# A change to a kernel

A Trainium2 kernel in raw Bass. Each change is traced through the code before it is run; then its result is given, and at the end why.

## The inputs

From the reference program:

~~~python
kernel_name = 'mk_adj_resnorm_d1_adj_r2_a3c173'
_drawn_inputs = setup_inputs
def setup_inputs(seed: int=0):
    np.random.seed(seed)
    _w = jnp.asarray
    def _rec_inputs():
        import jax
        import jax.numpy as jnp
        _gk = jax.random.key(seed)
        x = -0.006082 + 1.001 * jax.random.normal(jax.random.fold_in(_gk, 1), (128, 128, 64), jnp.float32)
        _a = jax.random.bernoulli(jax.random.fold_in(_gk, 2), 0.125, (128, 128, 128))
        _a = jnp.logical_or(_a, jnp.swapaxes(_a, -1, -2))
        _a = jnp.logical_or(_a, jnp.eye(128, dtype=bool))
        _af = _a.astype(jnp.float32)
        _af = _af * jax.random.uniform(jax.random.fold_in(_gk, 3), (128, 128, 128), jnp.float32, 0.05, 4.42607)
        adj = _af
        return (x, adj)
    x, adj = _rec_inputs()
    def _L0_gnn_setup():
        import jax, jax.numpy as jnp
        import numpy as np
        key = jax.random.key(seed)
        ks = jax.random.split(key, 6)
        B, N, F, H, O = (2, 256, 64, 192, 64)
        x = jax.random.normal(ks[0], (B, N, F), dtype=jnp.float32)
        adj = jax.random.normal(ks[1], (B, N, N), dtype=jnp.float32)
        W1 = jax.random.normal(ks[2], (2 * F, H), dtype=jnp.float32) * (1.0 / np.sqrt(2 * F))
        b1 = jax.random.normal(ks[3], (H,), dtype=jnp.float32) * 0.02
        W2 = jax.random.normal(ks[4], (H, O), dtype=jnp.float32) * (1.0 / np.sqrt(H))
        b2 = jax.random.normal(ks[5], (O,), dtype=jnp.float32) * 0.02
        return {'x': x, 'adj': adj, 'W1': W1, 'b1': b1, 'W2': W2, 'b2': b2}
    _L0_gnn_all = _L0_gnn_setup()
    _L0_gnn_in = {k: v for k, v in _L0_gnn_all.items() if k in ('W1', 'b1', 'W2', 'b2')}
    del _L0_gnn_all
    return {'x': x, 'adj': adj, 'L0_gnn_W1': _L0_gnn_in['W1'], 'L0_gnn_b1': _L0_gnn_in['b1'], 'L0_gnn_W2': _L0_gnn_in['W2'], 'L0_gnn_b2': _L0_gnn_in['b2']}
def setup_inputs(seed=0):
    import zlib
    import numpy as np
    out = dict(_drawn_inputs(seed))
    spreads = {}
    factors = {'L0_gnn_b1': 3.864}
    for name, (base, spread) in spreads.items():
        noise = np.random.default_rng([zlib.crc32(name.encode()), seed]).standard_normal(out[name].shape)
        drawn = base * np.exp(spread * noise) if base else spread * noise
        out[name] = jnp.asarray(drawn.astype(out[name].dtype))
    for name, factor in factors.items():
        out[name] = (out[name] * factor).astype(out[name].dtype)
    return out
~~~

## The kernel

This version passes the check below.

~~~python
from contextlib import ExitStack
import concourse.bass as bass
from concourse import mybir
F32 = mybir.dt.float32
F32R = mybir.dt.float32r
BF16 = mybir.dt.bfloat16
I32 = mybir.dt.int32
ALU = mybir.AluOpType
ACT = mybir.ActivationFunctionType
AX = mybir.AxisListType
def wait(engine, semaphore, count):
    if not isinstance(count, int) or count > 0:
        engine.wait_ge(semaphore, count)
def gnn_layer(nc, x, adj, W1, b1, W2, b2, out):
    B, N, F = x.shape
    H = W1.shape[1]
    O = W2.shape[1]
    P = 128
    assert N == P and W1.shape[0] == 2 * F and O == F and B % 2 == 0 and P < H <= P + F
    H2 = H - P
    PER_BANK = 2
    BANKS = 3
    CS = PER_BANK * BANKS
    C = 8
    SLOTS = C * CS
    OC = -(-(N - SLOTS) // CS)
    EPS = 1e-5
    with ExitStack() as ctx:
        def sb(name, shape, dt):
            return ctx.enter_context(nc.sbuf_tensor(name, shape, dt))
        def psum(name, shape, dt):
            return ctx.enter_context(nc.psum_tensor(name, shape, dt))
        def sem(name):
            return ctx.enter_context(nc.semaphore(name))
        ident = sb("ident", [P, P], F32)
        ident_r = sb("ident_r", [P, P], F32R)
        below = sb("below", [P, P], F32)
        below_r = sb("below_r", [P, P], F32R)
        slot_no = sb("slot_no", [P, SLOTS, P], BF16)
        w1a = sb("w1a", [F, H], F32)
        w1b = sb("w1b", [F, H], F32)
        w_uv = sb("w_uv", [F + 1, 2 * H], F32)
        w2_top = sb("w2_top", [P, O], F32)
        w2_low = sb("w2_low", [H2 + 1, O], F32)
        eps = sb("eps", [P, 1], F32)
        adj_in = sb("adj_in", [P, 2, N], F32)
        x_in = sb("x_in", [P, 2, F], F32)
        x_res = sb("x_res", [P, 2, F], F32)
        mask_t = sb("mask_t", [P, N], F32R)
        slot = sb("slot", [P, 2, N], BF16)
        max_deg = sb("max_deg", [1, 2], I32)
        x_t = sb("x_t", [F + 1, N], F32)
        uv = sb("uv", [P, 2 * H], F32)
        uv_r = [sb(f"uv_r{q}", [P, 2, 2 * H + 2], F32R) for q in range(2)]
        relu_u = sb("relu_u", [P, H], F32)
        abs_u = sb("abs_u", [P, 2, H], F32)
        pick_b = sb("pick_b", [P, C, CS * N], BF16)
        pick = [sb(f"pick{q}", [P, C, CS * N], F32R) for q in range(2)]
        part = sb("part", [P, C, H], F32)
        linear0 = sb("linear0", [P, H], F32)
        linear = sb("linear", [P, H], F32)
        acc = [sb(f"acc{q}", [P, H + 1], F32) for q in range(2)]
        over = sb("over", [P, H], F32)
        h_t = sb("h_t", [P, 2 * N], F32)
        z = sb("z", [P, F], F32)
        scrap0 = sb("scrap0", [P, F], F32)
        scrap1 = sb("scrap1", [P, F], F32)
        neg_mean = sb("neg_mean", [P, 1], F32)
        sq_sum = sb("sq_sum", [P, 1], F32)
        std = sb("std", [P, 1], F32)
        rstd = sb("rstd", [P, 1], F32)
        shift = sb("shift", [P, 1], F32)
        y = sb("y", [P, 2, F], F32)
        D = [psum(f"D{i}", [P, BANKS, 512], F32) for i in range(2)]
        pa = psum("pa", [P, 512], F32)
        pv = psum("pv", [P, 512], F32)
        s_w = sem("s_w")
        pool_const = sem("pool_const")
        const = sem("const")
        adj_in_s = [sem("adj_in_s0"), sem("adj_in_s1")]
        x_in_s = [sem("x_in_s0"), sem("x_in_s1")]
        x_res_s = [sem("x_res_s0"), sem("x_res_s1")]
        out_s = [sem("out_s0"), sem("out_s1")]
        adj_t_ready = sem("adj_t_ready")
        x_t_ready = sem("x_t_ready")
        rank_ready = sem("rank_ready")
        uv_ready = sem("uv_ready")
        mv_ready = sem("mv_ready")
        h_t_ready = sem("h_t_ready")
        y_ready = sem("y_ready")
        D_ready = sem("D_ready")
        mask_done = sem("mask_done")
        slot_done = sem("slot_done")
        picked = sem("picked")
        part_done = sem("part_done")
        deg_done = sem("deg_done")
        linear0_done = sem("linear0_done")
        linear_done = sem("linear_done")
        z_done = sem("z_done")
        rstd_done = sem("rstd_done")
        x_t_done = sem("x_t_done")
        uv_done = sem("uv_done")
        high_done = sem("high_done")
        abs_done = sem("abs_done")
        pick_done = sem("pick_done")
        h_t_done = sem("h_t_done")
        mean_done = sem("mean_done")
        sq_done = sem("sq_done")
        std_done = sem("std_done")
        shift_done = sem("shift_done")
        norm_done = sem("norm_done")
        low_done = sem("low_done")
        acc_done = sem("acc_done")
        o_pick = sem("o_pick")
        o_D = sem("o_D")
        o_step = sem("o_step")
        o_acc = sem("o_acc")
        def in_pairs(engine, graph, last=1):
            graph(0, 0)
            graph(1, 1)
            with engine.Fori(1, B // 2 - last) as i:
                graph(2 * i, 0)
                graph(2 * i + 1, 1)
            for b in range(B - 2 * last, B):
                graph(b, b % 2)
        def landed(b, q):
            return 8 * (b - q) + 16
        block = ctx.enter_context(nc.Block())
        @block.sync
        def _(sp):
            sp.dma_start(w1a[:], W1[0:F]).then_inc(s_w, 16)
            sp.dma_start(w1b[:], W1[F:2 * F]).then_inc(s_w, 16)
            sp.dma_start(w_uv[F:F + 1, 0:H], b1.rearrange("(a h) -> a h", a=1)).then_inc(s_w, 16)
            sp.dma_start(w2_top[:], W2[0:P]).then_inc(s_w, 16)
            sp.dma_start(w2_low[0:H2], W2[P:H]).then_inc(s_w, 16)
            sp.dma_start(w2_low[H2:H2 + 1], b2.rearrange("(a o) -> a o", a=1)).then_inc(s_w, 16)
            def load(b, q):
                wait(sp, adj_t_ready, b - 1)
                sp.dma_start(adj_in[:, q], adj[b]).then_inc(adj_in_s[q], 16)
                wait(sp, x_t_ready, b - 1)
                sp.dma_start(x_in[:, q], x[b]).then_inc(x_in_s[q], 16)
            def load_residual(b, q):
                wait(sp, z_done, b - 1)
                sp.dma_start(x_res[:, q], x[b]).then_inc(x_res_s[q], 16)
            def store(b, q):
                sp.wait_ge(norm_done, b + 1)
                sp.dma_start(out[b], y[:, q]).then_inc(out_s[q], 16)
            load(0, 0)
            load(1, 1)
            load_residual(0, 0)
            load(2, 0)
            def graph(b, q):
                if not isinstance(b, int) or b + 3 < B:
                    load(b + 3, 1 - q)
                if not isinstance(b, int) or b + 1 < B:
                    load_residual(b + 1, 1 - q)
                if not isinstance(b, int) or b > 0:
                    store(b - 1, 1 - q)
            in_pairs(sp, graph, last=2)
            store(B - 1, 1)
            for q in range(2):
                sp.wait_ge(out_s[q], 8 * B)
        @block.gpsimd
        def _(pool):
            nc.gpsimd.memset(ident[:], 0.0).then_inc(pool_const, 1)
            nc.gpsimd.memset(below[:], 1.0).then_inc(pool_const, 1)
            nc.gpsimd.memset(eps[:], EPS).then_inc(pool_const, 1)
            for q in range(2):
                nc.gpsimd.memset(uv_r[q][:, :, 2 * H:2 * H + 2].bitcast(F32), 0.0).then_inc(pool_const, 1)
            pool.wait_ge(pool_const, 5)
            for q in range(2):
                nc.gpsimd.memset(uv_r[q][:, 0, 2 * H:2 * H + 1].bitcast(F32), 1.0).then_inc(pool_const, 1)
            nc.gpsimd.affine_select(out=ident[:], in_=ident[:], compare_op=ALU.not_equal, fill=1.0, base=0,
                                    pattern=[[-1, P]], channel_multiplier=1).then_inc(pool_const, 1)
            nc.gpsimd.affine_select(out=below[:], in_=below[:], compare_op=ALU.is_ge, fill=0.0, base=0,
                                    pattern=[[-1, P]], channel_multiplier=1).then_inc(pool_const, 1)
            nc.gpsimd.iota(slot_no[:], [[1, SLOTS], [0, P]], base=1, channel_multiplier=0,
                           allow_small_or_imprecise_dtypes=True).then_inc(pool_const, 1)
            def low(b, q):
                pool.wait_ge(high_done, b + 1)
                nc.gpsimd.tensor_tensor(uv_r[q][:, 1, 0:2 * H], uv[:], uv_r[q][:, 0, 0:2 * H].bitcast(F32),
                                        ALU.subtract).then_inc(low_done, 1)
            def add_part(b, q, c):
                pool.wait_ge(part_done, C * b + c + 1)
                if c == 0:
                    pool.wait_ge(linear_done, b + 1)
                    wait(pool, h_t_ready, b - 1)
                    so_far = linear[:]
                else:
                    pool.wait_ge(acc_done, C * b + c)
                    so_far = acc[q][:, 0:H]
                nc.gpsimd.tensor_tensor(acc[q][:, 0:H], so_far, part[:, c], ALU.add).then_inc(acc_done, 1)
            low(0, 0)
            def graph(b, q):
                add_part(b, q, 0)
                add_part(b, q, 1)
                if not isinstance(b, int) or b + 1 < B:
                    low(b + 1, 1 - q)
                for c in range(2, C):
                    add_part(b, q, c)
            in_pairs(pool, graph)
        @block.scalar
        def _(act):
            def copy_x_t(b):
                act.wait_ge(x_t_ready, b + 1)
                wait(act, uv_ready, b)
                nc.scalar.activation(x_t[0:F, :], pa[0:F, 0:N], ACT.Copy).then_inc(x_t_done, 1)
            def copy_uv(b, q):
                act.wait_ge(uv_ready, b + 1)
                wait(act, low_done, b)
                wait(act, abs_done, b)
                nc.scalar.activation(uv[:], pa[:, 0:2 * H], ACT.Copy).then_inc(uv_done, 1)
                act.wait_ge(uv_done, b + 1)
                wait(act, D_ready, C * (b - 1) + 1)
                nc.scalar.activation(uv_r[q][:, 0, 0:2 * H], uv[:], ACT.Copy).then_inc(high_done, 1)
                wait(act, linear_done, b)
                nc.scalar.activation(relu_u[:], uv[:, 0:H], ACT.Relu)
                wait(act, part_done, C * (b - 1) + 1)
                nc.scalar.activation(abs_u[:, q], uv[:, 0:H], ACT.Abs).then_inc(abs_done, 1)
            def convert(b, q, c):
                act.wait_ge(picked, C * b + c + 1)
                nc.scalar.activation(pick[q][:, c], pick_b[:, c], ACT.Copy).then_inc(pick_done, 1)
            def copy_h_t(b):
                act.wait_ge(h_t_ready, b + 1)
                wait(act, y_ready, b)
                nc.scalar.activation(h_t[:, 0:N], pa[:, 0:N], ACT.Copy)
                nc.scalar.activation(h_t[0:H2 + 1, N:2 * N], pa[0:H2 + 1, N:2 * N], ACT.Copy).then_inc(h_t_done, 1)
            def moments(b):
                act.wait_ge(z_done, b + 1)
                nc.scalar.activation(scrap0[:], z[:], ACT.Copy, scale=-1.0 / F,
                                     accum_out=neg_mean[:]).then_inc(mean_done, 1)
                act.wait_ge(mean_done, b + 1)
                nc.scalar.activation(scrap1[:], z[:], ACT.Square, bias=neg_mean[:],
                                     accum_out=sq_sum[:]).then_inc(sq_done, 1)
                act.wait_ge(sq_done, b + 1)
                nc.scalar.activation(std[:], sq_sum[:], ACT.Sqrt, bias=eps[:], scale=1.0 / F).then_inc(std_done, 1)
            def normalise(b, q):
                act.wait_ge(rstd_done, b + 1)
                nc.scalar.activation(shift[:], neg_mean[:], ACT.Copy, scale=rstd[:]).then_inc(shift_done, 1)
                act.wait_ge(shift_done, b + 1)
                wait(act, out_s[q], landed(b, q) - 16)
                nc.scalar.activation(y[:, q], z[:], ACT.Identity, bias=shift[:],
                                     scale=rstd[:]).then_inc(norm_done, 1)
            act.wait_ge(pool_const, 10)
            copy_x_t(0)
            copy_uv(0, 0)
            for c in range(C):
                convert(0, 0, c)
            def graph(b, q):
                more = not isinstance(b, int) or b + 1 < B
                before = not isinstance(b, int) or b > 0
                if more:
                    copy_x_t(b + 1)
                    copy_uv(b + 1, 1 - q)
                if before:
                    copy_h_t(b - 1)
                if more:
                    for c in range(4):
                        convert(b + 1, 1 - q, c)
                if before:
                    moments(b - 1)
                if more:
                    for c in range(4, 6):
                        convert(b + 1, 1 - q, c)
                if before:
                    normalise(b - 1, 1 - q)
                if more:
                    for c in range(6, C):
                        convert(b + 1, 1 - q, c)
            in_pairs(act, graph)
            copy_h_t(B - 1)
            moments(B - 1)
            normalise(B - 1, 1)
        @block.vector
        def _(dve):
            dve.wait_ge(pool_const, 10)
            nc.vector.tensor_copy(ident_r[:], ident[:])
            nc.vector.tensor_copy(below_r[:], below[:])
            nc.vector.memset(x_t[F:F + 1, :], 1.0)
            nc.vector.memset(w_uv[F:F + 1, H:2 * H], 0.0)
            dve.wait_ge(s_w, 96)
            nc.vector.tensor_tensor(w_uv[0:F, 0:H], w1a[:], w1b[:], ALU.add)
            nc.vector.tensor_scalar(w_uv[0:F, H:2 * H], w1b[:], -1.0, None, ALU.mult)
            nc.vector.tensor_scalar(w2_top[:], w2_top[:], 0.5, None, ALU.mult)
            nc.vector.tensor_scalar(w2_low[:], w2_low[:], 0.5, None, ALU.mult).then_inc(const, 1)
            def make_mask(b):
                dve.wait_ge(adj_t_ready, b + 1)
                wait(dve, mv_ready, b)
                nc.vector.tensor_scalar(mask_t[:], pv[:, 0:N], 0.0, None, ALU.is_gt).then_inc(mask_done, 1)
            def number_slots(b, q):
                dve.wait_ge(rank_ready, b + 1)
                dve.wait_ge(mask_done, b + 1)
                nc.vector.tensor_tensor(slot[:, q], pv[:, 0:N], mask_t[:].bitcast(F32), ALU.mult)
                nc.vector.tensor_reduce(max_deg[0:1, q:q + 1], pv[0:1, 0:N], AX.X, ALU.max).then_inc(slot_done, 1)
            def pick_slots(b, q, c):
                dve.wait_ge(slot_done, b + 1)
                wait(dve, pick_done, C * (b - 1) + c + 1)
                nc.vector.tensor_tensor(pick_b[:, c].rearrange("p (s j) -> p s j", s=CS),
                                        slot[:, q].unsqueeze(1).to_broadcast([P, CS, N]),
                                        slot_no[:, CS * c:CS * c + CS], ALU.is_equal).then_inc(picked, 1)
            def linear_part(b, q):
                dve.wait_ge(mv_ready, b + 1)
                wait(dve, h_t_ready, b - 1)
                nc.vector.tensor_scalar(acc[q][:, H:H + 1], pv[:, H:H + 1], 2.0, None, ALU.mult).then_inc(deg_done, 1)
                dve.wait_ge(abs_done, b + 1)
                nc.vector.scalar_tensor_tensor(out=linear0[:], in0=abs_u[:, q], scalar=-float(SLOTS),
                                               in1=pv[:, 0:H], op0=ALU.mult, op1=ALU.add).then_inc(linear0_done, 1)
                dve.wait_ge(deg_done, b + 1)
                dve.wait_ge(linear0_done, b + 1)
                wait(dve, acc_done, C * (b - 1) + 1)
                nc.vector.scalar_tensor_tensor(out=linear[:], in0=relu_u[:], scalar=acc[q][:, H:H + 1],
                                               in1=linear0[:], op0=ALU.mult, op1=ALU.add).then_inc(linear_done, 1)
            def sum_abs(c, to):
                d = D[c % 2][:, :, 0:PER_BANK * H].rearrange("p b (s h) -> p h b s", s=PER_BANK)
                return nc.vector.tensor_reduce(to, d, AX.XY, ALU.add, apply_absolute_value=True)
            def sum_chunk(b, c):
                dve.wait_ge(D_ready, C * b + c + 1)
                wait(dve, acc_done, C * (b - 1) + c + 1)
                sum_abs(c, part[:, c]).then_inc(part_done, 1)
            def residual(b, q):
                dve.wait_ge(y_ready, b + 1)
                dve.wait_ge(x_res_s[q], landed(b, q))
                wait(dve, norm_done, b)
                nc.vector.tensor_tensor(z[:], pv[:, 0:F], x_res[:, q], ALU.add).then_inc(z_done, 1)
            def invert(b):
                dve.wait_ge(std_done, b + 1)
                nc.vector.reciprocal(rstd[:], std[:]).then_inc(rstd_done, 1)
            def overflow(b, q):
                most = nc.vector.value_load(max_deg[0:1, q:q + 1], min_val=0, max_val=N)
                with nc.vector.If(most > SLOTS):
                    dve.wait_ge(acc_done, C * (b + 1))
                    nc.vector.tensor_scalar(slot[:, q], slot[:, q], -float(SLOTS), None, ALU.add).then_inc(o_step, 1)
                    nc.vector.scalar_tensor_tensor(out=acc[q][:, 0:H], in0=abs_u[:, q], scalar=-float(OC * CS),
                                                   in1=acc[q][:, 0:H], op0=ALU.mult, op1=ALU.add).then_inc(o_acc, 1)
                    with dve.Fori(0, OC) as o:
                        dve.wait_ge(o_step, (OC + 1) * b + o + 1)
                        nc.vector.tensor_tensor(pick[q][:, 0].rearrange("p (s j) -> p s j", s=CS),
                                                slot[:, q].unsqueeze(1).to_broadcast([P, CS, N]),
                                                slot_no[:, 0:CS], ALU.is_equal).then_inc(o_pick, 1)
                        dve.wait_ge(o_D, OC * b + o + 1)
                        nc.vector.tensor_scalar(slot[:, q], slot[:, q], -float(CS), None, ALU.add).then_inc(o_step, 1)
                        sum_abs(0, over[:]).then_inc(o_acc, 1)
                        dve.wait_ge(o_acc, (2 * OC + 1) * b + 2 * o + 2)
                        nc.vector.tensor_tensor(acc[q][:, 0:H], acc[q][:, 0:H], over[:], ALU.add).then_inc(o_acc, 1)
                with nc.vector.Else():
                    nc.vector.sem_inc(o_step, OC + 1)
                    nc.vector.sem_inc(o_pick, OC)
                    nc.vector.sem_inc(o_acc, 2 * OC + 1)
            make_mask(0)
            number_slots(0, 0)
            for c in range(C):
                pick_slots(0, 0, c)
            linear_part(0, 0)
            def graph(b, q):
                more = not isinstance(b, int) or b + 1 < B
                before = not isinstance(b, int) or b > 0
                sum_chunk(b, 0)
                if more:
                    make_mask(b + 1)
                sum_chunk(b, 1)
                if more:
                    number_slots(b + 1, 1 - q)
                sum_chunk(b, 2)
                if more:
                    pick_slots(b + 1, 1 - q, 0)
                sum_chunk(b, 3)
                if more:
                    pick_slots(b + 1, 1 - q, 1)
                    pick_slots(b + 1, 1 - q, 2)
                sum_chunk(b, 4)
                if more:
                    linear_part(b + 1, 1 - q)
                    pick_slots(b + 1, 1 - q, 3)
                sum_chunk(b, 5)
                if before:
                    residual(b - 1, 1 - q)
                if more:
                    pick_slots(b + 1, 1 - q, 4)
                sum_chunk(b, 6)
                if more:
                    pick_slots(b + 1, 1 - q, 5)
                    pick_slots(b + 1, 1 - q, 6)
                if before:
                    invert(b - 1)
                sum_chunk(b, 7)
                if more:
                    pick_slots(b + 1, 1 - q, 7)
                overflow(b, q)
            in_pairs(dve, graph)
            residual(B - 1, 1)
            invert(B - 1)
        @block.tensor
        def _(pe):
            def transposes(b, q):
                if isinstance(b, int) and b < 3:
                    wait(pe, linear_done, b)
                    wait(pe, uv_done, b)
                wait(pe, z_done, b - 2)
                wait(pe, h_t_done, b - 2)
                pe.wait_ge(adj_in_s[q], landed(b, q))
                pe.wait_ge(x_in_s[q], landed(b, q))
                pe.transpose(pv[:, 0:N], adj_in[:, q], ident[:]).then_inc(adj_t_ready, 1)
                pe.transpose(pa[0:F, 0:N], x_in[:, q], ident[:]).then_inc(x_t_ready, 1)
            def count_neighbours(b):
                pe.wait_ge(mask_done, b + 1)
                pe.matmul(pv[:, 0:N], below_r[:], mask_t[:], start=True, stop=True).then_inc(rank_ready, 1)
            def project(b):
                pe.wait_ge(x_t_done, b + 1)
                pe.matmul(pa[:, 0:2 * H], x_t[:], w_uv[:], start=True, stop=True).then_inc(uv_ready, 1)
            def mask_times_v(b, q):
                pe.wait_ge(slot_done, b + 1)
                pe.wait_ge(high_done, b + 1)
                pe.wait_ge(low_done, b + 1)
                pe.matmul(pv[:, 0:H + 2], mask_t[:], uv_r[q][:, 0, H:2 * H + 2], start=True, stop=False)
                pe.matmul(pv[:, 0:H + 2], mask_t[:], uv_r[q][:, 1, H:2 * H + 2], start=False,
                          stop=True).then_inc(mv_ready, 1)
            def transpose_sum(b, q):
                pe.wait_ge(acc_done, C * (b + 1))
                wait(pe, uv_done, min(b + 3, B) if isinstance(b, int) else b + 3)
                pe.transpose(pa[:, 0:N], acc[q][:, 0:P], ident[:])
                pe.transpose(pa[0:H2 + 1, N:2 * N], acc[q][:, P:H + 1], ident[:]).then_inc(h_t_ready, 1)
            def project_back(b):
                pe.wait_ge(h_t_done, b + 1)
                wait(pe, linear_done, min(b + 3, B) if isinstance(b, int) else b + 3)
                pe.matmul(pv[:, 0:O], h_t[:, 0:N], w2_top[:], start=True, stop=False)
                pe.matmul(pv[:, 0:O], h_t[0:H2 + 1, N:2 * N], w2_low[:], start=False,
                          stop=True).then_inc(y_ready, 1)
            def differences(q, c, chunk):
                d = D[c % 2]
                for k in range(BANKS):
                    for part_no in range(2):
                        u = uv_r[q][:, part_no, 0:H].unsqueeze(1).to_broadcast([P, PER_BANK, H])
                        pe.matmul(d[:, k, 0:PER_BANK * H].rearrange("p (s h) -> p s h", s=PER_BANK),
                                  ident_r[:], u, start=part_no == 0, stop=False)
                for k in range(BANKS):
                    for s in range(PER_BANK):
                        one_hot = chunk[:, (PER_BANK * k + s) * N:(PER_BANK * k + s + 1) * N]
                        for part_no in range(2):
                            last = pe.matmul(d[:, k, s * H:s * H + H], one_hot, uv_r[q][:, part_no, H:2 * H],
                                             start=False, stop=s == PER_BANK - 1 and part_no == 1)
                return last
            def chunk(b, q, c):
                wait(pe, part_done, C * b + c - 1)
                pe.wait_ge(pick_done, C * b + c + 1)
                differences(q, c, pick[q][:, c]).then_inc(D_ready, 1)
            def overflow(b, q):
                most = nc.tensor.value_load(max_deg[0:1, q:q + 1], min_val=0, max_val=N)
                with nc.tensor.If(most > SLOTS):
                    with pe.Fori(0, OC) as o:
                        pe.wait_ge(o_pick, OC * b + o + 1)
                        differences(q, 0, pick[q][:, 0]).then_inc(o_D, 1)
                    pe.wait_ge(o_acc, (2 * OC + 1) * (b + 1))
                with nc.tensor.Else():
                    nc.tensor.sem_inc(o_D, OC)
            pe.wait_ge(const, 1)
            transposes(0, 0)
            count_neighbours(0)
            project(0)
            mask_times_v(0, 0)
            def graph(b, q):
                more = not isinstance(b, int) or b + 1 < B
                before = not isinstance(b, int) or b > 0
                chunk(b, q, 0)
                if more:
                    transposes(b + 1, 1 - q)
                chunk(b, q, 1)
                if more:
                    count_neighbours(b + 1)
                    project(b + 1)
                chunk(b, q, 2)
                if before:
                    transpose_sum(b - 1, 1 - q)
                chunk(b, q, 3)
                if more:
                    mask_times_v(b + 1, 1 - q)
                chunk(b, q, 4)
                if before:
                    project_back(b - 1)
                for c in range(5, C):
                    chunk(b, q, c)
                overflow(b, q)
            in_pairs(pe, graph)
            transpose_sum(B - 1, 1)
            project_back(B - 1)
_INS = ['x', 'adj', 'L0_gnn_W1', 'L0_gnn_b1', 'L0_gnn_W2', 'L0_gnn_b2']
_OUTS = [((128, 128, 64), 'float32')]
def kernel(**inputs):
    import numpy as _np
    import concourse.bacc as _bacc
    from concourse import mybir as _mybir
    from concourse.bass_utils import run_bass_kernel_spmd as _run
    nc = _bacc.Bacc("TRN2", target_bir_lowering=False, num_devices=1)
    arrays, args = {}, []
    for name in _INS:
        a = _np.ascontiguousarray(inputs[name])
        arrays[f"in_{name}_dram"] = a
        args.append(nc.dram_tensor(f"in_{name}_dram", a.shape, _mybir.dt.from_np(a.dtype), kind="ExternalInput").ap())
    for i, (shape, dtype) in enumerate(_OUTS):
        dt = _mybir.dt.from_np(_np.dtype(dtype))
        args.append(nc.dram_tensor(f"out_{i}_dram", shape, dt, kind="ExternalOutput").ap())
    gnn_layer(nc, *args)
    r = _run(nc, [arrays], core_ids=[0])
    got = tuple(r.results[0][f"out_{i}_dram"] for i in range(len(_OUTS)))
    return got[0]
~~~

## The check

Each version is built for the chip and then run in the instruction-level simulator with its race detector on. The run must end, and the outputs must be finite and agree with the reference within bounds. A version can fail by a data race, a semaphore race, a deadlock, NaN or inf, wrong values, a read of memory that it has not written, or a refusal by the build. The simulator fills memory that was never written with NaN and refuses most reads of bytes that still belong to an earlier tile.

## Change 1, to the kernel above

~~~diff
--- before.py
+++ after.py
@@ -21,9 +21,9 @@
     PER_BANK = 2
     BANKS = 3
     CS = PER_BANK * BANKS
-    C = 8
+    C = 7
     SLOTS = C * CS
-    OC = -(-(N - SLOTS) // CS)
+    OC = -(-(N - SLOTS - CS) // CS)
     EPS = 1e-5
     with ExitStack() as ctx:
         def sb(name, shape, dt):
@@ -36,7 +36,7 @@
         ident_r = sb("ident_r", [P, P], F32R)
         below = sb("below", [P, P], F32)
         below_r = sb("below_r", [P, P], F32R)
-        slot_no = sb("slot_no", [P, SLOTS, P], BF16)
+        slot_no = sb("slot_no", [P, SLOTS + CS, P], BF16)
         w1a = sb("w1a", [F, H], F32)
         w1b = sb("w1b", [F, H], F32)
         w_uv = sb("w_uv", [F + 1, 2 * H], F32)
@@ -54,9 +54,10 @@
         uv_r = [sb(f"uv_r{q}", [P, 2, 2 * H + 2], F32R) for q in range(2)]
         relu_u = sb("relu_u", [P, H], F32)
         abs_u = sb("abs_u", [P, 2, H], F32)
-        pick_b = sb("pick_b", [P, C, CS * N], BF16)
-        pick = [sb(f"pick{q}", [P, C, CS * N], F32R) for q in range(2)]
+        pick_b = sb("pick_b", [P, C + 1, CS * N], BF16)
+        pick = [sb(f"pick{q}", [P, C + 1, CS * N], F32R) for q in range(2)]
         part = sb("part", [P, C, H], F32)
+        part_x = sb("part_x", [P, H], F32)
         linear0 = sb("linear0", [P, H], F32)
         linear = sb("linear", [P, H], F32)
         acc = [sb(f"acc{q}", [P, H + 1], F32) for q in range(2)]
@@ -111,6 +112,10 @@
         norm_done = sem("norm_done")
         low_done = sem("low_done")
         acc_done = sem("acc_done")
+        x_D_ready = sem("x_D_ready")
+        x_part_done = sem("x_part_done")
+        x_less = sem("x_less")
+        x_acc_done = sem("x_acc_done")
         o_pick = sem("o_pick")
         o_D = sem("o_D")
         o_step = sem("o_step")
@@ -152,11 +157,12 @@
             def graph(b, q):
                 if not isinstance(b, int) or b + 3 < B:
                     load(b + 3, 1 - q)
+                if not isinstance(b, int) or b > 1:
+                    store(b - 2, q)
                 if not isinstance(b, int) or b + 1 < B:
                     load_residual(b + 1, 1 - q)
-                if not isinstance(b, int) or b > 0:
-                    store(b - 1, 1 - q)
             in_pairs(sp, graph, last=2)
+            store(B - 2, 0)
             store(B - 1, 1)
             for q in range(2):
                 sp.wait_ge(out_s[q], 8 * B)
@@ -174,7 +180,7 @@
                                     pattern=[[-1, P]], channel_multiplier=1).then_inc(pool_const, 1)
             nc.gpsimd.affine_select(out=below[:], in_=below[:], compare_op=ALU.is_ge, fill=0.0, base=0,
                                     pattern=[[-1, P]], channel_multiplier=1).then_inc(pool_const, 1)
-            nc.gpsimd.iota(slot_no[:], [[1, SLOTS], [0, P]], base=1, channel_multiplier=0,
+            nc.gpsimd.iota(slot_no[:], [[1, SLOTS + CS], [0, P]], base=1, channel_multiplier=0,
                            allow_small_or_imprecise_dtypes=True).then_inc(pool_const, 1)
             def low(b, q):
                 pool.wait_ge(high_done, b + 1)
@@ -190,6 +196,18 @@
                     pool.wait_ge(acc_done, C * b + c)
                     so_far = acc[q][:, 0:H]
                 nc.gpsimd.tensor_tensor(acc[q][:, 0:H], so_far, part[:, c], ALU.add).then_inc(acc_done, 1)
+            def add_extra(b, q):
+                most = nc.gpsimd.value_load(max_deg[0:1, q:q + 1], min_val=0, max_val=N)
+                with nc.gpsimd.If(most > SLOTS):
+                    pool.wait_ge(acc_done, C * (b + 1))
+                    nc.gpsimd.tensor_tensor(acc[q][:, 0:H], acc[q][:, 0:H], abs_u[:, q],
+                                            ALU.subtract).then_inc(x_less, 1)
+                    pool.wait_ge(x_less, b + 1)
+                    pool.wait_ge(x_part_done, b + 1)
+                    nc.gpsimd.tensor_tensor(acc[q][:, 0:H], acc[q][:, 0:H], part_x[:], ALU.add).then_inc(x_acc_done, 1)
+                with nc.gpsimd.Else():
+                    nc.gpsimd.sem_inc(x_less, 1)
+                    nc.gpsimd.sem_inc(x_acc_done, 1)
             low(0, 0)
             def graph(b, q):
                 add_part(b, q, 0)
@@ -198,6 +216,7 @@
                     low(b + 1, 1 - q)
                 for c in range(2, C):
                     add_part(b, q, c)
+                add_extra(b, q)
             in_pairs(pool, graph)
         @block.scalar
         def _(act):
@@ -216,9 +235,10 @@
                 wait(act, linear_done, b)
                 nc.scalar.activation(relu_u[:], uv[:, 0:H], ACT.Relu)
                 wait(act, part_done, C * (b - 1) + 1)
-                nc.scalar.activation(abs_u[:, q], uv[:, 0:H], ACT.Abs).then_inc(abs_done, 1)
+                wait(act, x_acc_done, b - 1)
+                nc.scalar.activation(abs_u[:, q], uv[:, 0:H], ACT.Abs, scale=float(CS)).then_inc(abs_done, 1)
             def convert(b, q, c):
-                act.wait_ge(picked, C * b + c + 1)
+                act.wait_ge(picked, (C + 1) * b + c + 1)
                 nc.scalar.activation(pick[q][:, c], pick_b[:, c], ACT.Copy).then_inc(pick_done, 1)
             def copy_h_t(b):
                 act.wait_ge(h_t_ready, b + 1)
@@ -244,30 +264,27 @@
             act.wait_ge(pool_const, 10)
             copy_x_t(0)
             copy_uv(0, 0)
-            for c in range(C):
+            for c in range(C + 1):
                 convert(0, 0, c)
             def graph(b, q):
                 more = not isinstance(b, int) or b + 1 < B
-                before = not isinstance(b, int) or b > 0
                 if more:
                     copy_x_t(b + 1)
                     copy_uv(b + 1, 1 - q)
-                if before:
+                if not isinstance(b, int) or b > 0:
                     copy_h_t(b - 1)
                 if more:
-                    for c in range(4):
+                    for c in range(3):
                         convert(b + 1, 1 - q, c)
-                if before:
-                    moments(b - 1)
-                if more:
-                    for c in range(4, 6):
-                        convert(b + 1, 1 - q, c)
-                if before:
-                    normalise(b - 1, 1 - q)
-                if more:
-                    for c in range(6, C):
+                if not isinstance(b, int) or b > 1:
+                    moments(b - 2)
+                    normalise(b - 2, q)
+                if more:
+                    for c in range(3, C + 1):
                         convert(b + 1, 1 - q, c)
             in_pairs(act, graph)
+            moments(B - 2)
+            normalise(B - 2, 0)
             copy_h_t(B - 1)
             moments(B - 1)
             normalise(B - 1, 1)
@@ -291,10 +308,11 @@
                 dve.wait_ge(rank_ready, b + 1)
                 dve.wait_ge(mask_done, b + 1)
                 nc.vector.tensor_tensor(slot[:, q], pv[:, 0:N], mask_t[:].bitcast(F32), ALU.mult)
+                wait(dve, x_acc_done, b - 1)
                 nc.vector.tensor_reduce(max_deg[0:1, q:q + 1], pv[0:1, 0:N], AX.X, ALU.max).then_inc(slot_done, 1)
             def pick_slots(b, q, c):
                 dve.wait_ge(slot_done, b + 1)
-                wait(dve, pick_done, C * (b - 1) + c + 1)
+                wait(dve, pick_done, (C + 1) * (b - 1) + c + 1)
                 nc.vector.tensor_tensor(pick_b[:, c].rearrange("p (s j) -> p s j", s=CS),
                                         slot[:, q].unsqueeze(1).to_broadcast([P, CS, N]),
                                         slot_no[:, CS * c:CS * c + CS], ALU.is_equal).then_inc(picked, 1)
@@ -303,7 +321,7 @@
                 wait(dve, h_t_ready, b - 1)
                 nc.vector.tensor_scalar(acc[q][:, H:H + 1], pv[:, H:H + 1], 2.0, None, ALU.mult).then_inc(deg_done, 1)
                 dve.wait_ge(abs_done, b + 1)
-                nc.vector.scalar_tensor_tensor(out=linear0[:], in0=abs_u[:, q], scalar=-float(SLOTS),
+                nc.vector.scalar_tensor_tensor(out=linear0[:], in0=abs_u[:, q], scalar=-float(C),
                                                in1=pv[:, 0:H], op0=ALU.mult, op1=ALU.add).then_inc(linear0_done, 1)
                 dve.wait_ge(deg_done, b + 1)
                 dve.wait_ge(linear0_done, b + 1)
@@ -325,68 +343,85 @@
             def invert(b):
                 dve.wait_ge(std_done, b + 1)
                 nc.vector.reciprocal(rstd[:], std[:]).then_inc(rstd_done, 1)
-            def overflow(b, q):
+            def spill(b, q, o):
+                dve.wait_ge(o_step, (OC + 1) * b + o + 1)
+                nc.vector.tensor_tensor(pick[q][:, 0].rearrange("p (s j) -> p s j", s=CS),
+                                        slot[:, q].unsqueeze(1).to_broadcast([P, CS, N]),
+                                        slot_no[:, 0:CS], ALU.is_equal).then_inc(o_pick, 1)
+                wait(dve, o_acc, 3 * (OC * b + o))
+                nc.vector.tensor_tensor(acc[q][:, 0:H], acc[q][:, 0:H], abs_u[:, q], ALU.subtract).then_inc(o_acc, 1)
+                dve.wait_ge(o_D, OC * b + o + 1)
+                nc.vector.tensor_scalar(slot[:, q], slot[:, q], -float(CS), None, ALU.add).then_inc(o_step, 1)
+                sum_abs(0, over[:]).then_inc(o_acc, 1)
+                dve.wait_ge(o_acc, 3 * (OC * b + o) + 2)
+                nc.vector.tensor_tensor(acc[q][:, 0:H], acc[q][:, 0:H], over[:], ALU.add).then_inc(o_acc, 1)
+            def beyond(b, q):
                 most = nc.vector.value_load(max_deg[0:1, q:q + 1], min_val=0, max_val=N)
                 with nc.vector.If(most > SLOTS):
-                    dve.wait_ge(acc_done, C * (b + 1))
-                    nc.vector.tensor_scalar(slot[:, q], slot[:, q], -float(SLOTS), None, ALU.add).then_inc(o_step, 1)
-                    nc.vector.scalar_tensor_tensor(out=acc[q][:, 0:H], in0=abs_u[:, q], scalar=-float(OC * CS),
-                                                   in1=acc[q][:, 0:H], op0=ALU.mult, op1=ALU.add).then_inc(o_acc, 1)
-                    with dve.Fori(0, OC) as o:
-                        dve.wait_ge(o_step, (OC + 1) * b + o + 1)
-                        nc.vector.tensor_tensor(pick[q][:, 0].rearrange("p (s j) -> p s j", s=CS),
-                                                slot[:, q].unsqueeze(1).to_broadcast([P, CS, N]),
-                                                slot_no[:, 0:CS], ALU.is_equal).then_inc(o_pick, 1)
-                        dve.wait_ge(o_D, OC * b + o + 1)
-                        nc.vector.tensor_scalar(slot[:, q], slot[:, q], -float(CS), None, ALU.add).then_inc(o_step, 1)
-                        sum_abs(0, over[:]).then_inc(o_acc, 1)
-                        dve.wait_ge(o_acc, (2 * OC + 1) * b + 2 * o + 2)
-                        nc.vector.tensor_tensor(acc[q][:, 0:H], acc[q][:, 0:H], over[:], ALU.add).then_inc(o_acc, 1)
+                    dve.wait_ge(x_D_ready, b + 1)
+                    wait(dve, x_acc_done, b)
+                    sum_abs(1, part_x[:]).then_inc(x_part_done, 1)
+                    with nc.vector.If(most > SLOTS + CS):
+                        dve.wait_ge(x_acc_done, b + 1)
+                        nc.vector.tensor_scalar(slot[:, q], slot[:, q], -float(SLOTS + CS), None,
+                                                ALU.add).then_inc(o_step, 1)
+                        spill(b, q, 0)
+                        with nc.vector.If(most > SLOTS + 2 * CS):
+                            with dve.Fori(1, OC) as o:
+                                spill(b, q, o)
+                        with nc.vector.Else():
+                            dve.wait_ge(o_acc, 3 * (OC * b + 1))
+                            nc.vector.sem_inc(o_step, OC - 1)
+                            nc.vector.sem_inc(o_pick, OC - 1)
+                            nc.vector.sem_inc(o_acc, 3 * (OC - 1))
+                    with nc.vector.Else():
+                        nc.vector.sem_inc(o_step, OC + 1)
+                        nc.vector.sem_inc(o_pick, OC)
+                        nc.vector.sem_inc(o_acc, 3 * OC)
                 with nc.vector.Else():
+                    nc.vector.sem_inc(x_part_done, 1)
                     nc.vector.sem_inc(o_step, OC + 1)
                     nc.vector.sem_inc(o_pick, OC)
-                    nc.vector.sem_inc(o_acc, 2 * OC + 1)
+                    nc.vector.sem_inc(o_acc, 3 * OC)
             make_mask(0)
             number_slots(0, 0)
-            for c in range(C):
+            for c in range(C + 1):
                 pick_slots(0, 0, c)
             linear_part(0, 0)
             def graph(b, q):
                 more = not isinstance(b, int) or b + 1 < B
-                before = not isinstance(b, int) or b > 0
                 sum_chunk(b, 0)
                 if more:
                     make_mask(b + 1)
                 sum_chunk(b, 1)
                 if more:
                     number_slots(b + 1, 1 - q)
+                    pick_slots(b + 1, 1 - q, 0)
+                if not isinstance(b, int) or b > 1:
+                    invert(b - 2)
                 sum_chunk(b, 2)
                 if more:
-                    pick_slots(b + 1, 1 - q, 0)
+                    pick_slots(b + 1, 1 - q, 1)
                 sum_chunk(b, 3)
                 if more:
-                    pick_slots(b + 1, 1 - q, 1)
+                    linear_part(b + 1, 1 - q)
                     pick_slots(b + 1, 1 - q, 2)
                 sum_chunk(b, 4)
                 if more:
-                    linear_part(b + 1, 1 - q)
                     pick_slots(b + 1, 1 - q, 3)
+                    pick_slots(b + 1, 1 - q, 4)
                 sum_chunk(b, 5)
-                if before:
-                    residual(b - 1, 1 - q)
-                if more:
-                    pick_slots(b + 1, 1 - q, 4)
-                sum_chunk(b, 6)
                 if more:
                     pick_slots(b + 1, 1 - q, 5)
                     pick_slots(b + 1, 1 - q, 6)
-                if before:
-                    invert(b - 1)
-                sum_chunk(b, 7)
+                sum_chunk(b, 6)
                 if more:
                     pick_slots(b + 1, 1 - q, 7)
-                overflow(b, q)
+                beyond(b, q)
+                if not isinstance(b, int) or b > 0:
+                    residual(b - 1, 1 - q)
             in_pairs(dve, graph)
+            invert(B - 2)
             residual(B - 1, 1)
             invert(B - 1)
         @block.tensor
@@ -416,6 +451,7 @@
                           stop=True).then_inc(mv_ready, 1)
             def transpose_sum(b, q):
                 pe.wait_ge(acc_done, C * (b + 1))
+                pe.wait_ge(x_acc_done, b + 1)
                 wait(pe, uv_done, min(b + 3, B) if isinstance(b, int) else b + 3)
                 pe.transpose(pa[:, 0:N], acc[q][:, 0:P], ident[:])
                 pe.transpose(pa[0:H2 + 1, N:2 * N], acc[q][:, P:H + 1], ident[:]).then_inc(h_t_ready, 1)
@@ -440,17 +476,36 @@
                                              start=False, stop=s == PER_BANK - 1 and part_no == 1)
                 return last
             def chunk(b, q, c):
-                wait(pe, part_done, C * b + c - 1)
-                pe.wait_ge(pick_done, C * b + c + 1)
+                if c == 0:
+                    wait(pe, part_done, C * b)
+                elif c == 1:
+                    wait(pe, x_part_done, b)
+                else:
+                    pe.wait_ge(part_done, C * b + c - 1)
+                pe.wait_ge(pick_done, (C + 1) * b + c + 1)
                 differences(q, c, pick[q][:, c]).then_inc(D_ready, 1)
-            def overflow(b, q):
+            def spill(b, q, o):
+                pe.wait_ge(o_pick, OC * b + o + 1)
+                differences(q, 0, pick[q][:, 0]).then_inc(o_D, 1)
+            def beyond(b, q):
                 most = nc.tensor.value_load(max_deg[0:1, q:q + 1], min_val=0, max_val=N)
                 with nc.tensor.If(most > SLOTS):
-                    with pe.Fori(0, OC) as o:
-                        pe.wait_ge(o_pick, OC * b + o + 1)
-                        differences(q, 0, pick[q][:, 0]).then_inc(o_D, 1)
-                    pe.wait_ge(o_acc, (2 * OC + 1) * (b + 1))
+                    pe.wait_ge(part_done, C * b + C - 1)
+                    pe.wait_ge(pick_done, (C + 1) * b + C + 1)
+                    differences(q, 1, pick[q][:, C]).then_inc(x_D_ready, 1)
+                    with nc.tensor.If(most > SLOTS + CS):
+                        spill(b, q, 0)
+                        with nc.tensor.If(most > SLOTS + 2 * CS):
+                            with pe.Fori(1, OC) as o:
+                                spill(b, q, o)
+                        with nc.tensor.Else():
+                            pe.wait_ge(o_acc, 3 * (OC * b + 1))
+                            nc.tensor.sem_inc(o_D, OC - 1)
+                        pe.wait_ge(o_acc, 3 * OC * (b + 1))
+                    with nc.tensor.Else():
+                        nc.tensor.sem_inc(o_D, OC)
                 with nc.tensor.Else():
+                    nc.tensor.sem_inc(x_D_ready, 1)
                     nc.tensor.sem_inc(o_D, OC)
             pe.wait_ge(const, 1)
             transposes(0, 0)
@@ -473,12 +528,11 @@
                 chunk(b, q, 3)
                 if more:
                     mask_times_v(b + 1, 1 - q)
-                chunk(b, q, 4)
+                for c in range(4, C):
+                    chunk(b, q, c)
+                beyond(b, q)
                 if before:
                     project_back(b - 1)
-                for c in range(5, C):
-                    chunk(b, q, c)
-                overflow(b, q)
             in_pairs(pe, graph)
             transpose_sum(B - 1, 1)
             project_back(B - 1)
~~~

### Trace

1. Hunks, in order.
 - C goes 8 to 7, SLOTS 48 to 42. OC = -(-(128-42-6)//6) = 14, as before.
 - `slot_no` keeps 48 rows, `pick_b` and `pick` keep 8 chunks, `part` loses 768 bytes and `part_x` adds 768.
 - New semaphores `x_D_ready`, `x_part_done`, `x_less`, `x_acc_done`.
 - SP: `store(b - 2, q)` moves ahead of `load_residual`; a tail `store(B - 2, 0)` is added.
 - Pool: `add_extra` on `acc`, `abs_u`, `part_x`.
 - ACT: `abs_u` is scaled by 6; `convert` counts by C + 1; the graph order changes, with `moments(b - 2)` and `normalise(b - 2, q)` after three converts.
 - DVE: `beyond` replaces `overflow`; `invert(b - 2)` comes after `pick_slots(b + 1, 1 - q, 0)`; `residual(b - 1)` goes to the end.
 - PE: `chunk` waits change; `beyond` uses D[1] for the extra chunk and D[0] for spills; `project_back(b - 1)` goes last.

2. Space and indices. The byte total is unchanged apart from nothing net (768 out, 768 in). Chunk 7 reads `slot_no[:, 42:48]` from the 48 rows that the iota writes. In range.

3. Arithmetic. Is |u| subtracted often enough? `abs_u` now holds 6|u|; `scalar=-float(C)` subtracts 42|u|, the same as SLOTS. `add_extra` takes 6|u| more, and each spill 6|u|. Fourteen spills after 48 slots reach 132, at least 128. The values are consistent.

4. D banks. With C odd, chunk 6 uses D[0] and the next graph's chunk 0 also uses D[0]. Is that overwrite early? `wait(pe, part_done, C * b)` requires the sum of chunk 6 of graph b-1. The extra chunk on D[1] waits `part_done, C * b + C - 1`, which for b=0 is 6, the sum of chunk 5. The next chunk 1 waits `x_part_done, b`. These close the reuse.

5. `max_deg` across Pool. Could `number_slots(b+1)` overwrite what Pool still reads for b-1? It waits `x_acc_done` at b, met by graphs 0..b-1, and Pool's load precedes its increment. `slot_done` precedes the picks that Pool's `part_done` wait depends on. `abs_u` rewrite for b+1 waits `x_acc_done` at b as well. Closed.

6. Spill counts. Per graph `o_step` gets 1 + 14 = 15, `o_pick` 14, `o_acc` 42. The branch with one spill adds 2+13, 1+13 and 3+39. The sequencer increments there follow `dve.wait_ge(o_acc, 3 * (OC * b + 1))`. They agree.

7. SP order. Graph 2 issues `load(5)`, `store(0)` on `norm_done` 1, then `load_residual(3)` on `z_done` 2. Stores cover 0..125 in the graphs and 126, 127 after them. Each store depends on `normalise(b - 2)`, which sits in ACT's graph b, so ACT has to be followed.

8. First trips. Before graph 0, DVE makes picks 0..7 of graph 0 and ACT converts them (`picked` 8). In graph 0, `b > 1` is false, so no moments and no invert; ACT's converts 0..7 of graph 1 match DVE's picks, `picked` 16. In graph 1 the same happens for graph 2, `picked` 24. ACT's `copy_h_t(0)` needs `h_t_ready` 1 from `transpose_sum(0)` after PE's chunk (1, 2); its D and pick inputs are available. DVE ends graph 1 with `residual(0, 0)`, whose `y_ready` 1 comes from `project_back(0)` at the end of PE's graph 1; `z_done` becomes 1.

9. Graph 2 on DVE, in program order: `sum_chunk(2, 0)`, `make_mask(3)`, `sum_chunk(2, 1)`, `number_slots(3)`, `pick_slots(3, 1, 0)` bringing `picked` to 25, then `invert(0)`. That begins with `dve.wait_ge(std_done, b + 1)`, here `std_done` ≥ 1. `pick_slots(3, 1, 1)` is behind it, after `sum_chunk(2, 2)`.

10. Who raises `std_done` to 1? Only `moments`. In graphs 0 and 1 ACT does not call it. In graph 2 ACT runs `copy_x_t(3)`, `copy_uv(3, 1)`, `copy_h_t(1)`, then `for c in range(3): convert(b + 1, 1 - q, c)`, and only then `moments(0)`.

11. What do those converts wait for? `act.wait_ge(picked, (C + 1) * b + c + 1)` with b=3 gives 25, 26, 27 for c=0, 1, 2. The first is met by step 9. The second needs 26, raised by `pick_slots(3, 1, 1)`, which DVE has not reached because it stands at `invert(0)`.

12. Could anything else free either side? `picked` is incremented nowhere but in `pick_slots`, and `std_done` nowhere but in `moments`. Each engine has its own instruction stream and, as the Trainium skill's architecture overview puts it, engines meet only through semaphores; a stream does not skip a wait that stands in front of it. So DVE waits for ACT's `moments(0)`, ACT waits for DVE's pick 1 of graph 3. The cycle is closed at 25 against 26, whatever the timing.

13. Was this arranged differently before? There ACT converted four chunks before `moments(b - 1)`, while DVE's `invert(b - 1)` came after picks 0..6, so the converts were always fed. The move of `invert` up to just after pick 0 dropped that margin: it needs at most one convert ahead of `moments`, and the code has three.

14. Remaining places. `project_back(b - 1)` after `beyond` waits `linear_done` b+2, set by `linear_part(b+1)` in the same DVE graph; for graph 127 it is min(129, 128) = 128. `transposes(b+1)` waits `z_done` b-1, given at the end of graph b-1. The `x_acc_done` and `x_part_done` sequencer increments in a later Else come after waits that needed the earlier graph's value through PE's chunk 1 or `copy_uv` chains. Nothing there fails sooner than graph 2.

15. Forecast: graphs 0 and 1 should run, and in graph 2 DVE should stop at `std_done` ≥ 1 and ACT at `picked` ≥ 26. PE, Pool and SP then stop behind them. The fault lies on every schedule and data set; a hang is expected.

Verdict before the run: it deadlocks (chance of passing: 2 in 100).

### Result

The version deadlocked.

~~~text
DeadlockException: Deadlock detected!
simulate(): machine quiescent with 7 timeline(s) still parked — deadlock:
  Core 0: ACT waits for DVE, DVE waits for ACT.
  The program has branches, so an instruction said to be still to come may never run.
  Core 0: ACT is stuck at I-637 (Activation, kernel.py:242): picked (Sem121) is 25 and must be >= 26. DVE I-1178 (TensorTensor, kernel.py:316) adds 1 on each pass of its loop, and DVE is stuck in that loop at I-1180; 23 more instructions would add to it.
  Core 0: DVE is stuck at I-1180 (Reciprocal, kernel.py:345): std_done (Sem136) is 0 and must be >= 1. ACT I-647 (Activation, kernel.py:256) would add 1, but comes 6 instructions after I-637, where ACT is stuck; 5 more instructions would add to it.
  Core 0: SP is stuck at I-3476 (FusedRegOps, just before kernel.py:152): norm_done (Sem138) is 0 and must be >= 1. ACT I-656 (Activation, kernel.py:262) would add 1, but comes 9 instructions after I-637, where ACT is stuck; 5 more instructions would add to it.
  Core 0: PE is stuck at I-2455 (RegisterAlu, just before kernel.py:469): part_done (Sem122) is 16 and must be >= 17. DVE I-1152 (TensorReduce, kernel.py:333) adds 1 on each pass of its loop, and DVE is stuck in that loop at I-1180; 27 more instructions would add to it.
  Core 0: PL is stuck at I-305 (EventSemaphore, just before kernel.py:198): part_done (Sem122) is 16 and must be >= 17. DVE I-1152 (TensorReduce, kernel.py:333) adds 1 on each pass of its loop, and DVE is stuck in that loop at I-1180; 27 more instructions would add to it.
~~~

## Trying a fix

Steps 9 to 12 found it. ACT's I-637 is the second convert of graph 3 (`picked` 25, needs 26); DVE's I-1180 is `invert(0)` (`std_done` 0, needs 1). SP, PE and PL wait behind. Only one convert may precede `moments(b - 2)`; shortening ACT's range leaves DVE's order alone.

~~~diff
--- before.py
+++ after.py
@@ -275,5 +275,5 @@
                     copy_h_t(b - 1)
                 if more:
-                    for c in range(3):
+                    for c in range(1):
                         convert(b + 1, 1 - q, c)
                 if not isinstance(b, int) or b > 1:
@@ -281,5 +281,5 @@
                     normalise(b - 2, q)
                 if more:
-                    for c in range(3, C + 1):
+                    for c in range(1, C + 1):
                         convert(b + 1, 1 - q, c)
             in_pairs(act, graph)
~~~

ACT's one early convert needs `picked` 25, which DVE raises before `invert(0)`; `moments(0)` then supplies `std_done` 1 and `normalise(0, 0)` takes its `rstd_done`. All eight converts remain, in order, so no count or space changes. A fault hidden behind graph 2 is the main risk: the reuse of `pv`, `z` and `acc`, the tail graphs and the spill counts were recounted and appear closed. A pass is likely. Chance of passing: 88 in 100.

The patched version passed the check.

The pass confirms that ACT's shorter lead closes the cycle in the simulator; the patched version was not run on a chip. The patch cures the fault and adds no wait. It gives up the change's placement of converts 1 and 2 ahead of `moments(b - 2)`; they now come after `normalise(b - 2, q)`. Another place to mend is DVE: `invert(b - 2)` after `pick_slots(b + 1, 1 - q, 2)`, which was not run.

## Why change 1 failed

The rule comes from the code: each engine issues its own stream in order, and a wait holds everything behind it. Before the change, ACT's four converts ahead of `moments(b - 1)` were fed by DVE's picks 0 to 6 ahead of `invert(b - 1)`.

A chip would hang too, because the cycle is made of the program's own waits. The Trainium skill's page on debugging hangs lists unsatisfiable semaphore waits as a cause.

The trace in hindsight. Both forecasts were right: the hang in the trace and the pass of the patched version. Steps 9 to 12 decided the first, and they hold.

Recounted and found to agree: OC 14, `picked` 8, 16 and 24 after the first fills, `o_acc` 42 per graph, 132 slots covered, `linear_done` 128 at graph 127.

The failing run got through graphs 0 and 1, as step 15 said, and stopped in graph 2. The pass of the patched version, which keeps the D bank waits, the `x_` semaphores and the spill code, supports steps 4 to 6 for the simulator only, and only on the branches that the run's data took. Step 14's remark on the later Else increments stayed general and quoted no closing line.

To carry over. When a wait for one engine's result is moved earlier in a software-pipelined stream, count how many items this engine has produced by then, and compare that with how many the other engine must consume before it reaches the increment. Run this count in the first graph where the moved call is active, here graph 2.
